# A change to a kernel

A Trainium2 kernel in raw Bass. Each change is traced through the code before it is run; then its result is given, and at the end why.

## The inputs

The reference program's inputs, by name, type and shape:

~~~text
L0_attn_x: float32 [2, 1024, 128]
L0_attn_miu_x: float32 [1, 1, 128]
L0_attn_lambda_: float32 [5, 1, 1, 128]
L0_attn_A_lora: float32 [128, 160]
L0_attn_B_lora: float32 [5, 32, 128]
L0_attn_td_miu: float32 [1, 1, 128]
L0_attn_td_A: float32 [128, 64]
L0_attn_td_B: float32 [64, 128]
L0_attn_u: float32 [2, 64]
L0_attn_Wr: float32 [128, 128]
L0_attn_Wk: float32 [128, 128]
L0_attn_Wv: float32 [128, 128]
L0_attn_Wg: float32 [128, 128]
L0_attn_Wo: float32 [128, 128]
L0_attn_gn_gamma: float32 [128]
L0_attn_gn_beta: float32 [128]
L0_ffn_router_w: float32 [128, 16]
L0_ffn_w1: float32 [16, 128, 256]
L0_ffn_b1: float32 [16, 256]
L0_ffn_w2: float32 [16, 256, 128]
L0_ffn_b2: float32 [16, 128]
L0_c: float32 [2, 128]
L0_wmod: float32 [128, 768]
L1_attn_Wq: float32 [128, 512]
L1_attn_Wk: float32 [128, 512]
L1_attn_Wv: float32 [128, 512]
L1_attn_Wo: float32 [512, 128]
L1_ffn_gate_w: float32 [8, 128]
L1_ffn_w1: float32 [8, 128, 704]
L1_ffn_w2: float32 [8, 704, 128]
L1_ffn_w3: float32 [8, 128, 704]
L1_c: float32 [2, 128]
L1_wmod: float32 [128, 768]
~~~

## The kernel

This version passes the check below. Parts that the changes do not touch are left out, as marked.

~~~python
from contextlib import ExitStack
import numpy as np
import concourse.bass as bass
from concourse import mybir
F32 = mybir.dt.float32
I32 = mybir.dt.int32
U32 = mybir.dt.uint32
ALU = mybir.AluOpType
ACT = mybir.ActivationFunctionType
AX = mybir.AxisListType
P = 128
BATCH, SEQ, C = 2, 1024, 128
CHUNKS = SEQ // P
TILES = BATCH * CHUNKS
LN_EPS = 1e-5
RW_HEADS, RW_DIM = 2, 64
# ... lines 17 to 19 left out
LEAF = 32
# ... lines 21 to 28 left out
GROUPS = HL_HEADS * HL_DIM // P
HPG = P // HL_DIM
GAMMA = 0.99
E1, E1_LIVE, F1 = 8, 4, 704
FULL1 = F1 // P
TAIL1 = F1 - FULL1 * P
T1 = 256
ROUTED1 = CHUNKS - 1
CAP1 = ROUTED1 * BATCH * P
TILES1 = 2 * ROUTED1 * BATCH * P // T1 + E1_LIVE - 1
ALL1 = TILES1 + E1_LIVE
SLOTS1 = E1_LIVE * CAP1 + (E1_LIVE - 1) * T1
PAY = C + 4
MAIN1 = FULL1 * P
EXPERT1 = 2 * F1 + (FULL1 + 1) * C
def shape_constants():
# ... lines 45 to 63 left out
    parts["pair"] = 2 * (row + SEQ * np.repeat(np.arange(BATCH), 2) - P) + np.tile(np.arange(2), BATCH)
# ... lines 65 to 69 left out
    at, cols = {}, 0
    for name, a in parts.items():
        at[name] = (cols, cols + a.shape[1])
        cols += a.shape[1]
    return at, np.concatenate([np.asarray(a, np.float32) for a in parts.values()], axis=1)
CONST_AT, _ = shape_constants()
CONST_COLS = max(b for _, b in CONST_AT.values())
def bass_adaln_stack(nc, t, out):
    ctx = ExitStack()
    with ctx:
        def sb(name, shape, dt=F32):
            return ctx.enter_context(nc.sbuf_tensor(name, shape, dt))
        def sem(name):
            return ctx.enter_context(nc.semaphore(name))
# ... lines 84 to 96 left out
        pair = ctx.enter_context(nc.psum_tensor("pair", [P, 1024], F32))
# ... lines 98 to 104 left out
        t["moe1_slots"] = nc.dram_tensor("moe1_slots", (SLOTS1, PAY), F32, kind="Internal").ap()
        t["moe1_out"] = nc.dram_tensor("moe1_out", (2 * BATCH * SEQ + T1, C), F32, kind="Internal").ap()
        t["moe1_w"] = nc.dram_tensor("moe1_w", (E1_LIVE, P, EXPERT1), F32, kind="Internal").ap()
        t["moe0_slots"] = nc.dram_tensor("moe0_slots", (SLOTS, PAY0), F32, kind="Internal").ap()
# ... lines 109 to 127 left out
        with nc.cleanup_on_exit():
            rwkv_phase(nc, t, const, x_bc, eps_pow, mod_col, mod_row, bank, pair, cst, W0T, s_w0, mv0, rstd0, W1, s_w1,
                       s_w2, sbw[:, 0], h_all, blank, s_fill, router, s_router, gate, s_gate)
        halves = [pair[:, 0:512], pair[:, 512:1024]]
        with nc.sbuf_tensor("hT_all", [P, TILES, P], F32) as hT_all:
# ... lines 133 to 135 left out
            with nc.cleanup_on_exit():
                layer1_phase(nc, t, const, x_sb, x_bc, eps_pow, sbw[:, 1], mod_col, mod_row, quad, bank, pair, cst,
# ... lines 138 to 153 left out
def setup_phase(nc, t, const, x_sb, eps_pow, mod_col, mod_row, sbw, bank, cst, W0T, s_w0, mv, rstd,
                blank):
    with ExitStack() as ctx:
        def sb(name, shape, dt=F32):
            return ctx.enter_context(nc.sbuf_tensor(name, shape, dt))
        def sem(name):
            return nc.alloc_semaphore(name)
# ... lines 161 to 178 left out
        stats = sb("stats", [P, TILES, 6])
        block = ctx.enter_context(nc.Block())
        @block.sync
        def _(sp):
# ... lines 183 to 185 left out
            for b in range(BATCH):
                sp.dma_start(x_sb[:, b * CHUNKS:(b + 1) * CHUNKS, :],
# ... lines 188 to 208 left out
        def _(dve):
# ... lines 210 to 216 left out
            for c in range(TILES):
                dve.bn_stats(stats[:, c, :], x_sb[:, c, :]).then_inc(s_stat, 1)
            dve.wait_ge(s_stat, TILES)
            for c in range(TILES):
                dve.bn_aggr(mv[:, c, :], stats[:, c, :]).then_inc(s_var, 1)
# ... lines 222 to 248 left out
        def _(pe):
            pe.wait_ge(s_silu, 3)
            pe.wait_ge(s_wmod, 16)
            for layer in range(2):
                for n, part in enumerate((0, 1, 3, 4)):
                    at = (layer * 4 + n) * 2
                    last = pe.matmul(bank[0][:, at:at + 2], wmod[:, layer, part * C:(part + 1) * C],
                                     silu_c[:, layer, :], start=True, stop=True)
            last.then_inc(s_cols, 1)
            for layer in range(2):
                for g, part in enumerate((2, 5)):
                    for b in range(BATCH):
                        at = (g * 2 + b) * C
                        pe.matmul(bank[1 + layer][:, at:at + C], silu_c[:, layer, b:b + 1].to_broadcast([P, P]),
                                  wmod[:, layer, part * C:(part + 1) * C], start=True, stop=True)
                for k, part in enumerate((3, 4)):
                    for b in range(BATCH):
                        at = (k * 2 + b) * C
                        last = pe.matmul(bank[3 + layer][:, at:at + C], silu_c[:, layer, b:b + 1].to_broadcast([P, P]),
                                         wmod[:, layer, part * C:(part + 1) * C], start=True, stop=True)
                last.then_inc(s_rows, 1)
def rwkv_phase(nc, t, const, x_bc, eps_pow, mod_col, mod_row, bank, pair, cst, W0T, s_w0, mv, rstd, W1, s_w1, s_w2, sbw,
               h_all, blank, s_fill, router, s_router, gate, s_gate1):
    with ExitStack() as ctx:
        def sb(name, shape, dt=F32):
            return ctx.enter_context(nc.sbuf_tensor(name, shape, dt))
        def sem(name):
            return nc.alloc_semaphore(name)
        N = BATCH * P
# ... lines 278 to 364 left out
        def mixed(f):
            at = N if f == 3 else 0
            return bank[(1, 2, 3, 0, 0)[f]][:, at:at + N]
        @block.sync
        def _(sp):
# ... lines 370 to 376 left out
            sp.dma_start(staged[:, :, 0:F1], w3).then_inc(s_w2, 16)
            sp.dma_start(staged[:, :, F1:F1 + TAIL1], w1[:, :, MAIN1:F1]).then_inc(s_w2, 16)
            sp.dma_start(staged[:, :, F1 + TAIL1:2 * F1], w1[:, :, 0:MAIN1]).then_inc(s_w2, 16)
            for e in range(E1_LIVE):
                sp.dma_start(t["moe1_w"][e, :, 2 * F1:2 * F1 + MAIN1].rearrange("p (f n) -> p f n", f=FULL1),
                             t["moe_w2"][e, 0:MAIN1, :].rearrange("(f p) n -> p f n", p=P)).then_inc(s_w2, 16)
            sp.dma_start(staged[0:TAIL1, :, 2 * F1 + MAIN1:],
                         t["moe_w2"][:, MAIN1:F1, :].rearrange("e p n -> p e n")).then_inc(s_w2, 16)
            sp.dma_start(staged[TAIL1:P, :, 2 * F1 + MAIN1:],
                         blank[TAIL1:P, 0:1, 0:C].to_broadcast([P - TAIL1, E1_LIVE, C])).then_inc(s_w2, 16)
            slots = t["moe1_slots"].rearrange("(q k p) n -> k p q n", k=2, p=P)
            for k in range(2):
                sp.dma_start(slots[k], blank[:, k:k + 1, :].to_broadcast([P, SLOTS1 // T1, PAY])).then_inc(s_fill, 16)
# ... lines 390 to 394 left out
        def steps(eng, front, step, tail):
            front()
            step(0, 0, True, False)
            for j in range(0, CHUNKS // 2 - 1):
                step(j * 2 + 1, 1, True, True)
                step(j * 2 + 2, 0, True, True)
            step(CHUNKS - 1, 1, False, True)
            for part in tail:
                part(CHUNKS - 1, 1)
        @block.vector
        def _(dve):
# ... lines 406 to 410 left out
            def norm(n):
                dve.tensor_copy(hT[:, :, 0:1], hT[:, :, P:P + 1]).then_inc(s_xn, 1)
                for b in range(BATCH):
                    dve.tensor_scalar(xn[:, b, :], x_bc[:, b, bass.ds(n, 1), :],
                                      mv[:, bass.ds(n + b * CHUNKS, 1), 0:1], rstd[:, bass.ds(n + b * CHUNKS, 1)],
# ... lines 416 to 441 left out
            def normalise(n, q):
# ... lines 443 to 471 left out
            def step(i, q, prepare, tail):
# ... lines 473 to 483 left out
                for m in lv:
# ... lines 485 to 492 left out
                    if tail and m == 0:
                        normalise(i - 1, 1 - q)
# ... lines 495 to 504 left out
                scores = pair[:, :].rearrange("p (u n) -> p u n", u=4)
# ... lines 506 to 524 left out
            steps(dve, front, step, (statistics, normalise, output, moe_input))
        @block.gpsimd
        def _(pool):
# ... lines 528 to 584 left out
            pool.wait_ge(s_iter, CHUNKS + 1)
        @block.scalar
        def _(act):
# ... lines 588 to 626 left out
            def step(i, q, prepare, tail):
# ... lines 628 to 650 left out
                scores = pair[:, :].rearrange("p (u n) -> p u n", u=4)
# ... lines 652 to 659 left out
        def _(pe):
# ... lines 661 to 707 left out
            def leaf_scores(slot, k_op, r_op):
                for u in range(4):
                    h, b = u // 2, u % 2
                    rows = slice(h * RW_DIM, (h + 1) * RW_DIM)
                    for k in range(4):
                        cols = slice(b * P + k * LEAF, b * P + (k + 1) * LEAF)
                        pe.matmul(pair[k * LEAF:(k + 1) * LEAF, u * 256 + slot * LEAF:u * 256 + (slot + 1) * LEAF],
                                  k_op[rows, cols], r_op[rows, cols], start=True, stop=True,
# ... lines 716 to 729 left out
            def step(i, q, prepare, tail):
# ... lines 731 to 740 left out
                for m in (1, 2, 3, 4):
# ... lines 742 to 751 left out
                    elif m == 2:
# ... lines 753 to 761 left out
                for b in range(BATCH):
                    for k in (0, 2):
                        s0 = b * P + k * LEAF
                        for h in range(RW_HEADS):
                            rows, at = slice(h * RW_DIM, (h + 1) * RW_DIM), (h * BATCH + b) * 256
                            pe.matmul(pair[k * LEAF:(k + 1) * LEAF, at + 224:at + 256],
                                      kl[5][rows, s0:s0 + LEAF], rl[5][rows, s0 + LEAF:s0 + 2 * LEAF], start=True,
                                      stop=True, tile_position=(h * RW_DIM, k * LEAF))
                for b in range(BATCH):
                    for h in range(RW_HEADS):
                        rows, at = slice(h * RW_DIM, (h + 1) * RW_DIM), (h * BATCH + b) * 256
                        last = pe.matmul(pair[0:64, at + 160:at + 224], kl[6][rows, b * P:b * P + 64],
# ... lines 774 to 809 left out
def expert_phase(nc, t, const, h_pay, bank, cst, router, s_router, gate, gate_rows, s_gate, yt, weight, s_back):
    with ExitStack() as ctx:
        def sb(name, shape, dt=F32):
            return ctx.enter_context(nc.sbuf_tensor(name, shape, dt))
        def sem(name):
            return nc.alloc_semaphore(name)
        GROUP = 4
        NG = TILES // GROUP
        DEPTH = len(bank)
        HALF = DEPTH // 2
# ... lines 820 to 845 left out
        hid = [sb(f"e_hid{k}", [P, 2, P]) for k in range(DEPTH)]
# ... lines 847 to 865 left out
        def _(sp):
            sp.wait_ge(s_zero, 3)
            slots = t["moe0_slots"].rearrange("(q p a) n -> q p (a n)", p=P, a=8)
            for q in range(FILLS):
                sp.dma_start(slots[q], zero[:, :, :].rearrange("p a n -> p (a n)")).then_inc(s_fill, 16)
# ... lines 871 to 931 left out
        def _(act):
# ... lines 933 to 941 left out
            for i in range(0, ROUNDS):
                for k in range(DEPTH):
                    act.wait_ge(e_up, i * DEPTH + (k + 1))
                    for f in range(2):
                        act.activation(hid[k][:, f, :], bank[k][:, f * P:(f + 1) * P], ACT.Gelu,
                                       bias=weights[k][:, 2 * F0 + f:2 * F0 + f + 1]).then_inc(e_gelu, 1)
        @block.vector
        def _(dve):
# ... lines 950 to 1004 left out
            for i in range(0, ROUNDS):
# ... lines 1006 to 1015 left out
                first, second = range(HALF), range(HALF, DEPTH)
                inputs(first)
                inputs(second)
                results(first)
                results(second)
        @block.tensor
        def _(pe):
            pe.sem_inc(e_y, DEPTH)
            pe.wait_ge(s_router, 16)
            def logits(g):
# ... lines 1026 to 1031 left out
            for g in range(NG):
# ... lines 1033 to 1035 left out
                if g:
                    logits(g - 1)
            logits(NG - 1).then_inc(s_logit, 1)
# ... lines 1039 to 1051 left out
            for i in range(0, ROUNDS):
# ... lines 1053 to 1065 left out
                def downs(half):
                    for k in half:
                        pe.wait_ge(e_gelu, i * (2 * DEPTH) + (2 * k + 2))
                        for f in range(2):
                            pe.matmul(down(k), hid[k][:, f, :], weights[k][:, F0 + f * P:F0 + (f + 1) * P],
# ... lines 1071 to 1074 left out
                first, second = range(HALF), range(HALF, DEPTH)
                transposes(first)
                ups(first)
                transposes(second)
                downs(first)
# ... lines 1080 to 1084 left out
def layer1_phase(nc, t, const, x_sb, x_bc, eps_pow, sbw, mod_col, mod_row, quad, bank, pair, cst, hT_all, W, s_w1, s_w2,
                 s_fill, gate_rows, yt, weight, s_back, out):
    with ExitStack() as ctx:
        def sb(name, shape, dt=F32):
            return ctx.enter_context(nc.sbuf_tensor(name, shape, dt))
        def sem(name):
            return nc.alloc_semaphore(name)
        PER = BATCH * GROUPS
        UNITS = CHUNKS * PER
        LAST = UNITS - PER
# ... lines 1095 to 1098 left out
        qk = [sb(f"h_qk{k}", [P, 2, P]) for k in range(PER)]
        vt = [sb(f"h_vt{k}", [P, P]) for k in range(PER)]
        kqt = [sb(f"h_kqt{k}", [P, 2, P]) for k in range(PER)]
        kg = [sb(f"h_kg{k}", [P, 2, P]) for k in range(PER)]
        masked = [sb(f"h_masked{k}", [P, HPG, 3 * P]) for k in range(4)]
        aT = [sb(f"h_aT{k}", [P, P]) for k in range(PER)]
        gT = [sb(f"h_gT{k}", [P, P]) for k in range(PER)]
        oT = [sb(f"h_oT{k}", [P, P]) for k in range(PER)]
        states = [sb(f"h_state{k}", [P, 3 * D]) for k in range(PER)]
        added = [sb(f"h_added{b}", [P, C]) for b in range(BATCH)]
        proj, token, left, right = pair[:, 0:512], pair[:, 512:1024], bank[4], bank[5]
        s_zero, s_hT, s_proj, s_qkv = sem("h_s_zero"), sem("h_s_hT"), sem("h_s_proj"), sem("h_s_qkv")
        s_tok, s_kqt, s_ng, s_outc = sem("h_s_tok"), sem("h_s_kqt"), sem("h_s_ng"), sem("h_s_outc")
# ... lines 1112 to 1145 left out
        s_gset = sem("g_s_gset")
# ... lines 1147 to 1157 left out
                                                  sem("r1_ohs"), sem("r1_cum"))
        r_rank, r_place, r_slot, r_gap, r_eg, r_cw = (sem("r1_rank"), sem("r1_place"), sem("r1_slot"), sem("r1_gap"),
                                                      sem("r1_eg"), sem("r1_cw"))
        r_pay, r_sent = sem("r1_pay"), [sem(f"r1_sent{q}") for q in range(2)]
        s_cnt, s_tab, s_table = sem("g_s_cnt"), sem("g_s_tab"), sem("g_s_table")
        NT, NB = ALL1, 3
        F = range(FULL1 + 1)
        wt = [sb(f"f_w{k}", [P, EXPERT1]) for k in range(NB)]
        xg = [sb(f"f_xg{k}", [P, 2, PAY]) for k in range(NB)]
        xT = [sb(f"f_xT{k}", [P, T1]) for k in range(2)]
        xT_last = sb("f_xT_last", [P, T1])
        sa = [sb(f"f_sa{k}", [P, T1]) for k in range(3)]
        hid = [sb(f"f_hid{k}", [P, FULL1 + 1, T1]) for k in range(2)]
        token_of = [sb(f"f_token{k}", [P, 2], U32) for k in range(2)]
        yg = [sb(f"f_y{k}", [P, 2, C]) for k in range(2)]
        y_last = sb("f_y_last", [P, BATCH, C])
# ... lines 1174 to 1180 stand in the diff
        f_turn, f_xT, f_up, f_sa, f_hid = sem("f_s_turn"), sem("f_s_xT"), sem("f_s_up"), sem("f_s_sa"), sem("f_s_hid")
# ... lines 1182 to 1188 stand in the diff
            return i + (k + d) // PER, (k + d) % PER
        def live(i, k, d, last=UNITS):
            return not isinstance(i, int) or 0 <= i * PER + k + d < last
        def upto(n, most):
            return min(n, most) if isinstance(n, int) else n
        def filled(i, k):
            return upto(i * PER + k + 2, UNITS + 3)
        def steps(eng, step):
            step(0, -2)
            step(0, -1)
            for i in range(2):
                for k in range(PER):
                    step(i, k)
            for n in range(0, CHUNKS - 3):
                for k in range(PER):
# ... lines 1204 to 1214 stand in the diff
            return n * len(F) + f
        def up_bank(n, f):
            return quad[:, block_of(n, f) % 4, :]
        def x_of(n):
            return xT[n % 2] if n < TILES1 else xT_last
        def entering(c, b):
# ... lines 1221 to 1227 stand in the diff
            def enter(c, b):
                pe.wait_ge(p_xn, c * BATCH + b + 1)
                pe.transpose(entering(c, b), pxn[:, b, :], cst("ident")).then_inc(p_turn, 1)
            for _ in range(9):
                pe.matmul(bank[2][:, 0:2 * P], cst("ident"), const[:, 0:2 * P], start=True, stop=True)
            for b in range(BATCH):
                enter(0, b)
            pe.wait_ge(p_hT, BATCH)
            pe.wait_ge(s_w1, 16 * 4)
            pe.sem_inc(s_qkv, 2)
            pe.sem_inc(s_kqt, 2)
            pe.sem_inc(s_ng, 3)
            pe.sem_inc(s_mask, 1)
            pe.sem_inc(s_gc, 1)
            pe.sem_inc(s_oc, 3)
            pe.sem_inc(s_ac, 1)
            def project(i, k):
                now = i * PER + k
                m, q = unit(i, k, 2)
                b, j = q // GROUPS, q % GROUPS
                cols = slice(j * P, (j + 1) * P)
# ... lines 1249 to 1251 left out
                if 0 <= i < CHUNKS - 1 and k in (4, 5):
# ... lines 1253 to 1255 left out
                pe.matmul(proj[:, 0:P], W["q"][:, cols], hT[b][:, :], start=True, stop=True)
                pe.matmul(proj[:, P:2 * P], W["k"][:, cols], hT[b][:, :], start=True, stop=True)
                pe.matmul(proj[:, 2 * P:3 * P], hT[b][:, :], W["v"][:, cols], start=True,
                          stop=True).then_inc(s_proj, 1)
            def token_major(i, k):
                now = i * PER + k
                pe.wait_ge(s_kqt, upto((now + 2) * 2, UNITS * 2 + 2))
                pe.wait_ge(s_ng, upto(now + 2, UNITS + 3))
                if k % GROUPS == 3 and live(i, k, -4):
                    pe.wait_ge(s_outc, i * BATCH + (k - 3) // GROUPS)
# ... lines 1266 to 1281 left out
                if last is not None:
                    last.then_inc(s_tok, 1)
            def products(i, k):
                now = i * PER + k
# ... lines 1286 to 1299 left out
                if last is not None:
                    last.then_inc(s_row, 1)
            def from_states(i, k):
                now = i * PER + k
                pe.wait_ge(s_gc, upto(now + 1, UNITS + 1))
                pe.wait_ge(s_oc, now + 1)
                if live(i, k, 0):
                    pe.wait_ge(s_st, now + 1)
                pe.nop(nofuse=True)
                if live(i, k, 0):
                    for h in H:
                        pe.matmul(left[head(h), 0:P], states[k][head(h), 2 * D:3 * D], qk[k][head(h), 1, :],
                                  start=True, stop=False, tile_position=(h * D, h * D), skip_group_check=True)
                if live(i, k, -2):
                    q = unit(i, k, -2)[1]
                    for part, of in ((2, aT[q][:, :]), (1, qk[q][:, 0, :])):
                        for h in H:
                            pe.matmul(left[head(h), P:2 * P], states[q][head(h), part * D:(part + 1) * D],
                                      of[head(h), :], start=(part == 2 and not live(i, k, 0)), stop=False,
                                      tile_position=(h * D, h * D), skip_group_check=True)
# ... lines 1320 to 1326 stand in the diff
                    for h in H:
                        pe.matmul(right[head(h), 0:P], states[k][head(h), 0:D], qk[k][head(h), 0, :], start=True,
                                  stop=False, tile_position=(h * D, h * D), skip_group_check=True)
            def rank(m):
                pe.wait_ge(r_ohs, m + 1)
                pe.wait_ge(r_cum, m * 2 + 1)
                pe.nop(nofuse=True)
                pe.matmul(right[:, 232:240], cst("before"), ohs[:, :, :].rearrange("p b e -> p (b e)"), start=False,
                          stop=False, skip_group_check=True)
                pe.matmul(right[:, 232:240], cst("ones"), cum[:, :, :].rearrange("p b e -> p (b e)"), start=False,
                          stop=True, skip_group_check=True).then_inc(r_rank, 1)
            def from_chunk(i, k):
                new, old = masked[(k - 1) % 4], masked[(k - 3) % 4]
                if live(i, k, 0):
                    for h in H:
                        last = pe.matmul(left[head(h), 0:P], vt[k][:, head(h)], new[:, h, P:2 * P], start=False,
                                         stop=True, tile_position=(0, h * D), skip_group_check=True)
                if live(i, k, -2):
                    q = unit(i, k, -2)[1]
                    for h in H:
                        pe.matmul(left[head(h), P:2 * P], vt[q][:, head(h)], new[:, h, 2 * P:3 * P], start=False,
                                  stop=False, tile_position=(0, h * D), skip_group_check=True)
                    for h in H:
                        last = pe.matmul(left[head(h), P:2 * P], kg[q][:, 1, head(h)], old[:, h, 0:P], start=False,
# ... lines 1351 to 1357 stand in the diff
                    for h in H:
                        last = pe.matmul(right[head(h), 0:P], kg[k][:, 0, head(h)], new[:, h, 0:P], start=False,
                                         stop=True, tile_position=(0, h * D), skip_group_check=True)
                if live(i, k, -2, LAST):
                    q = unit(i, k, -2)[1]
                    for h in H:
                        pe.matmul(right[head(h), P:P + 2 * D], kqt[q][:, 0, head(h)], kg[q][:, :, head(h)],
                                  start=False, stop=True, tile_position=(0, h * D), skip_group_check=True)
                    for h in H:
                        last = pe.matmul(right[head(h), P + 2 * D:P + 3 * D], kqt[q][:, 1, head(h)],
                                         vt[q][:, head(h)], start=False, stop=True, tile_position=(0, h * D),
                                         skip_group_check=True)
                if last is not None:
                    last.then_inc(s_right, 1)
            def step(i, k):
                if live(i, k, 2):
                    project(i, k)
                if live(i, k, 1) or live(i, k, -1) or live(i, k, -3):
                    token_major(i, k)
                if (i, k) == COUNT:
                    pe.wait_ge(r_cum, ROUTED1 * 2)
                    pe.matmul(proj[:, 3 * P:3 * P + E], cst("ones"), cum[:, 0, :], start=True,
                              stop=True).then_inc(s_cnt, 1)
                if live(i, k, 1) or live(i, k, -1) or live(i, k, -2):
                    products(i, k)
                if live(i, k, 0) or live(i, k, -2):
                    from_states(i, k)
                    from_chunk(i, k)
            steps(pe, step)
# ... lines 1387 to 1393 stand in the diff
                if n < TILES1:
                    pe.wait_ge(f_x[n % NB], n // NB * 16 + 16)
                else:
                    pe.wait_ge(r_h, CHUNKS * BATCH)
                for k in range(2):
                    rows = xg[n % NB][:, k, 0:C] if n < TILES1 else pays[(CHUNKS - 1) % 2][:, k, 0, 0:C]
                    last = pe.transpose(turned[:, k * P:(k + 1) * P], rows, cst("ident"))
                last.then_inc(f_turn, 1)
            def up(n, f):
                w = wt[n % NB]
                if f == 0:
                    pe.wait_ge(f_xT, min(n, TILES1) + 1)
                    pe.wait_ge(f_w[n % NB], n // NB * 16 + 16)
                if block_of(n, f) >= 4:
                    pe.wait_ge(f_hid, block_of(n, f) - 3)
                if f < FULL1:
                    pe.matmul(up_bank(n, f)[:, 0:T1], w[:, F1 + TAIL1 + f * P:F1 + TAIL1 + (f + 1) * P], x_of(n)[:, :],
                              start=True, stop=True)
                    pe.matmul(up_bank(n, f)[:, T1:2 * T1], w[:, f * P:(f + 1) * P], x_of(n)[:, :], start=True,
                              stop=True).then_inc(f_up, 1)
                else:
                    pe.matmul(up_bank(n, f)[:, 0:T1], w[:, MAIN1:F1 + TAIL1], x_of(n)[:, :], start=True,
                              stop=True).then_inc(f_up, 1)
# ... lines 1417 to 1422 stand in the diff
                    cols = slice(k * P, (k + 1) * P)
# ... lines 1424 to 1430 stand in the diff
                up(n, 0)
                up(n, 1)
                if n:
                    down(n - 1)
                up(n, 2)
                up(n, 3)
                if n < TILES1:
                    turn(n + 1)
                up(n, 4)
                up(n, 5)
            down(NT - 1)
        @block.scalar
        def _(act):
            act.sem_inc(s_x, BATCH)
            def enter(c, b):
                act.wait_ge(p_turn, c * BATCH + b + 1)
                act.activation(hT_all[:, b * CHUNKS + c, :], entering(c, b), ACT.Identity, bias=mod_col[:, 1, 0, b:b + 1],
# ... lines 1448 to 1450 left out
            def step(i, k):
                now = i * PER + k
# ... lines 1453 to 1467 left out
                                   scale=cst("decay_inv")[:, 0:1]).then_inc(s_kqt, 1)
                if live(i, k, -1):
                    q = unit(i, k, -1)[1]
                    act.wait_ge(s_tok, filled(i, k))
                    act.activation(kg[q][:, 1, :], token[:, 2 * P:3 * P], ACT.Copy, scale=-1.0).then_inc(s_ng, 1)
                if k % GROUPS == 2 and live(i, k, -3):
                    m, q = unit(i, k, -3)
                    b = q // GROUPS
                    act.wait_ge(s_tok, filled(i, k))
                    act.wait_ge(s_x, m * BATCH + (b + 1))
                    act.activation(added[b][:, :], token[:, 3 * P:4 * P], ACT.Copy,
                                   scale=cst("decay_out")[:, 0:1]).then_inc(s_outc, 1)
                if live(i, k, 0):
                    act.wait_ge(s_left, now + 1)
                    act.activation(gT[k][:, :], left[:, 0:P], ACT.Copy).then_inc(s_gc, 1)
                if live(i, k, -2):
# ... lines 1484 to 1490 stand in the diff
                act.wait_ge(r_gap, m + 1)
                act.activation(eg[:, :], gap[:, :], ACT.Exp).then_inc(r_eg, 1)
            steps(act, step)
            act.activation(warm[:, :], cst("ones")[:, 0:1], ACT.Silu)
            def turn(n):
                act.wait_ge(f_turn, n + 1)
                act.activation(x_of(n)[:, :], turned, ACT.Copy).then_inc(f_xT, 1)
            def silu(n, f):
                g = block_of(n, f)
                act.wait_ge(f_up, g + 1)
                if g >= 3:
                    act.wait_ge(f_hid, g - 2)
                if f < FULL1:
                    act.activation(sa[g % 3][:, :], up_bank(n, f)[:, 0:T1], ACT.Silu).then_inc(f_sa, 1)
                else:
                    act.activation(sa[g % 3][0:TAIL1, :], up_bank(n, f)[TAIL1:P, 0:T1], ACT.Silu).then_inc(f_sa, 1)
            turn(0)
            for n in range(NT):
                for f in F:
                    silu(n, f)
                    if f == 3 and n < TILES1:
                        turn(n + 1)
                if n == LATE:
                    weigh(CHUNKS - 1)
        @block.vector
# ... lines 1516 to 1521 stand in the diff
            dve.sem_inc(s_st, PER)
            def join(c):
                for g in (range(1) if c == 0 else range(1, 1 + BATCH)):
                    dve.wait_ge(s_back[g], 16)
                for b in range(BATCH):
                    dve.scalar_tensor_tensor(out=yt_bc[:, b, c, :], in0=yt_bc[:, b, c, :],
                                             scalar=weight[:, b * CHUNKS + c:b * CHUNKS + c + 1],
                                             in1=mod_row[:, 0, 1, b, :], op0=ALU.mult, op1=ALU.mult).then_inc(p_scaled, 1)
                dve.wait_ge(p_scaled, c * BATCH + BATCH)
                dve.tensor_tensor(x_bc[:, :, c, :], x_bc[:, :, c, :], yt_bc[:, :, c, :], ALU.add).then_inc(p_added, 1)
                dve.wait_ge(p_added, c + 1)
                for b in range(BATCH):
                    dve.bn_stats(pst[:, b, :], x_bc[:, b, c, :]).then_inc(p_st, 1)
                dve.wait_ge(p_st, c * 4 + 2)
                for b in range(BATCH):
                    dve.bn_aggr(pmv[:, b, :], pst[:, b, :]).then_inc(p_st, 1)
# ... lines 1538 to 1546 left out
            def stats(m):
# ... lines 1548 to 1554 left out
            def normalise(m):
# ... lines 1556 to 1567 left out
            def logits(m):
# ... lines 1569 to 1571 left out
            def top2(m, count=True):
# ... lines 1573 to 1598 left out
            def slots(m):
                dve.wait_ge(r_place, m * 2 + 1)
                dve.tensor_reduce(place_of[:, :], place[:, :, :, :].rearrange("p b k e -> p (b k) e"), AX.X,
                                  ALU.add).then_inc(r_place, 1)
                dve.tensor_tensor(cum[:, 0, :], cum[:, 1, :], ohs[:, 1, :], ALU.add).then_inc(r_cum, 1)
                dve.wait_ge(r_place, m * 2 + 2)
                if m >= 2:
                    dve.wait_ge(r_sent[m % 2], m // 2 * 64)
                dve.tensor_copy(slots_of[m % 2][:, :], place_of[:, :]).then_inc(r_slot, 1)
            def weights(m):
                pay = pays[m % 2]
                dve.wait_ge(r_eg, m + 1)
                dve.tensor_scalar(den[:, :], eg[:, :], 1.0, None, ALU.add).then_inc(r_cw, 1)
                dve.wait_ge(r_cw, m * 3 + 1)
                dve.reciprocal(pay[:, :, 0, C + 1], den[:, :]).then_inc(r_cw, 1)
                dve.wait_ge(r_cw, m * 3 + 2)
                dve.tensor_tensor(pay[:, :, 1, C + 1], eg[:, :], pay[:, :, 0, C + 1], ALU.mult).then_inc(r_cw, 1)
            def step(i, k):
                now = i * PER + k
                if live(i, k, -1):
# ... lines 1619 to 1625 stand in the diff
                    q = unit(i, k, -3)[1]
                    dve.scalar_tensor_tensor(out=states[q][:, :], in0=states[q][:, :], scalar=GAMMA ** P,
                                             in1=right[:, P:P + 3 * D], op0=ALU.mult, op1=ALU.add).then_inc(s_st, 1)
# ... lines 1629 to 1637 stand in the diff
                if live(i, k, 1) or live(i, k, -1):
                    dve.wait_ge(s_row, now + 2)
                    dve.tensor_tensor(masked[k % 4][:, :, a * P:z * P], quad[:, :, a * P:z * P],
                                      cst("causal")[:, None, a * P:z * P].to_broadcast([P, HPG, (z - a) * P]),
                                      ALU.mult).then_inc(s_mask, 1)
                if 0 <= i < CHUNKS - 1 and k == 1:
# ... lines 1644 to 1650 stand in the diff
                dve.tensor_scalar(cnt_i[:, :], proj[0:1, 3 * P:3 * P + E], float(T1 - 1), None, ALU.add).then_inc(s_tab, 1)
                dve.wait_ge(s_tab, 1)
                dve.tensor_scalar(cnt_i[:, :], cnt_i[:, :], 8, None, ALU.logical_shift_right).then_inc(s_tab, 1)
                dve.wait_ge(s_tab, 2)
                dve.tensor_copy(ends[:, :], cnt_i[:, :]).then_inc(s_tab, 1)
                dve.wait_ge(s_tab, 3)
                dve.scalar_tensor_tensor(out=ntile[:, :], in0=cst("iota16")[0:1, 0:E], scalar=-float(CAP1 // T1),
                                         in1=ends[:, :], op0=ALU.mult, op1=ALU.add).then_inc(s_tab, 1)
                dve.wait_ge(s_tab, 4)
                dve.tensor_tensor_scan(ends[:, :], cst("ones")[0:1, 0:E], ntile[:, :], 0.0, ALU.mult,
                                       ALU.add).then_inc(s_tab, 1)
                dve.wait_ge(s_tab, 5)
                dve.tensor_tensor(le[:, :, :], ends[:, None, :].to_broadcast([1, TILES1, E]),
                                  cst("iota_tile")[0:1, :, None].to_broadcast([1, TILES1, E]), ALU.is_le).then_inc(s_tab, 1)
                dve.wait_ge(s_tab, 6)
                dve.tensor_reduce(te[:, :], le[:, :, :], AX.X, ALU.add).then_inc(s_tab, 1)
# ... lines 1667 to 1672 left out
                dve.scalar_tensor_tensor(out=rt[:, :], in0=te[:, :], scalar=float(CAP1 // T1), in1=bt[:, :], op0=ALU.mult,
# ... lines 1674 to 1677 left out
                dve.tensor_scalar(row_of[:, :], rt[:, :], float(T1), None, ALU.mult).then_inc(s_table, 1)
            steps(dve, step)
            z = CHUNKS - 1
            stats(z)
            normalise(z)
            def gate_in(n, f):
# ... lines 1684 to 1687 left out
                if f < FULL1:
                    dve.tensor_tensor(hid[n % 2][:, f, :], sa[g % 3][:, :], up_bank(n, f)[:, T1:2 * T1], ALU.mult)\
                        .then_inc(f_hid, 1)
                else:
                    dve.tensor_tensor(hid[n % 2][0:TAIL1, f, :], sa[g % 3][0:TAIL1, :], up_bank(n, f)[0:TAIL1, 0:T1],
                                      ALU.mult).then_inc(f_hid, 1)
            def result(n):
                for k in range(2):
                    dve.wait_ge(f_down, n * 2 + k + 1)
                    if n < TILES1:
                        if k == 0 and n >= 2:
                            dve.wait_ge(f_sent[n % 2], n // 2 * 32)
                        dve.tensor_scalar(yg[n % 2][:, k, :], acc[k], xg[n % NB][:, k, C + 1:C + 2], None, ALU.mult)\
                            .then_inc(f_y, 1)
                    elif n == TILES1:
                        dve.tensor_scalar(y_last[:, k, :], acc[k], cw[:, k, 0:1], None, ALU.mult).then_inc(f_y, 1)
                    else:
                        e = n - TILES1
                        dve.wait_ge(f_y, (n - 1) * 2 + k + 1)
                        dve.scalar_tensor_tensor(out=y_last[:, k, :], in0=acc[k], scalar=cw[:, k, e:e + 1],
# ... lines 1708 to 1720 left out
            for n in range(NT):
# ... lines 1722 to 1725 left out
                for f in range(2, FULL1 + 1):
                    gate_in(n, f)
                if n == LATE - 1:
                    logits(z)
                    top2(z, False)
# ... lines 1731 to 1733 left out
            for b in range(BATCH):
                dve.wait_ge(f_y, (NT - 1) * 2 + b + 1)
                dve.tensor_tensor(y_last[:, b, :], y_last[:, b, :], mod_row[:, 1, 1, b, :], ALU.mult).then_inc(f_last, 1)
            for b in range(BATCH):
                dve.wait_ge(f_last, b + 1)
                dve.tensor_tensor(x_sb[:, b * CHUNKS + z, :], x_sb[:, b * CHUNKS + z, :], y_last[:, b, :], ALU.add)\
                    .then_inc(f_last, 1)
        @block.gpsimd
        def _(pool):
# ... lines 1743 to 1751 left out
            def add(i, b):
                n = i * BATCH + (b + 1)
                pool.wait_ge(s_outc, n)
# ... lines 1755 to 1767 left out
                    pool.wait_ge(r_h, m * BATCH + (b + 1))
                    pool.tensor_tensor(gprod[:, b, :, :], gate_rows[:, :, :],
                                       pays[m % 2][:, b, 0:1, 0:C].to_broadcast([P, E, C]), ALU.mult).then_inc(r_gl, 1)
            def payload(m):
                pay = pays[m % 2]
                pool.wait_ge(r_h, m * BATCH + BATCH)
                pool.nop(nofuse=True)
                pool.tensor_copy(pay[:, :, 1, 0:C], pay[:, :, 0, 0:C]).then_inc(r_pay, 1)
                pool.tensor_scalar(pay[:, :, :, C], pay[:, :, :, C], float(4 * P), None, ALU.add).then_inc(r_pay, 1)
            def ready(m):
                pool.wait_ge(r_pay, m * 2 + 2)
                pool.wait_ge(r_slot, m + 1)
                pool.wait_ge(r_cw, m * 3 + 3)
                pool.nop(nofuse=True)
            def send(m, b, k):
                pay, slot = pays[m % 2], slots_of[m % 2]
# ... lines 1784 to 1794 stand in the diff
            for q in range(2):
                pool.tensor_scalar(pays[q][:, :, :, C], cst("pair").rearrange("p (b k) -> p b k", b=BATCH),
                                   float(2 * P * (q - 1)), None, ALU.add).then_inc(s_gset, 1)
            pool.wait_ge(s_gset, 4)
            spread(0)
            for b in range(BATCH):
                fetch(0, b)
            pool.wait_ge(s_fill, 32)
            def chunk(i, first=2, last=False):
                if first >= 2:
                    ready(i - 2)
                    send(i - 2, 0, 0)
                    pool.wait_ge(s_proj, i * PER + 4)
                    send(i - 2, 0, 1)
                if first >= 1:
                    add(i - 1, 1)
                if not last:
                    spread(i + 1)
                    pool.wait_ge(s_proj, i * PER + GROUPS)
                    fetch(i + 1, 0)
                if first >= 1:
                    deviation(i - 1)
                if first >= 2:
                    send(i - 2, 1, 0)
# ... lines 1819 to 1829 stand in the diff
            for n in range(0, CHUNKS - 3):
# ... lines 1831 to 1837 stand in the diff
                pool.wait_ge(f_x[n % NB], n // NB * 16 + 16)
                if n >= 1:
                    pool.wait_ge(f_sent[(n - 1) % 2], (n + 1) // 2 * 32)
                pool.tensor_copy(token_of[n % 2][:, :], xg[n % NB][:, :, C]).then_inc(f_tok, 1)
            def scatter(n):
                pool.wait_ge(f_tok, n + 1)
                for k in range(2):
                    pool.wait_ge(f_y, n * 2 + k + 1)
                    pool.indirect_dma_start(out=t["moe1_out"], out_offset=bass.IndirectOffsetOnAxis(
                        ap=token_of[n % 2][:, k:k + 1], axis=0), in_=yg[n % 2][:, k, :], in_offset=None)\
                        .then_inc(f_sent[n % 2], 16)
            for n in range(TILES1):
                tokens(n)
                scatter(n)
                if n == 0:
                    products(z)
            for b in range(BATCH):
                part = slice(b * CHUNKS, b * CHUNKS + ROUTED1)
                pool.wait_ge(f_back[b], 16)
                pool.tensor_tensor(back[b][:, :, 0, :], back[b][:, :, 0, :], back[b][:, :, 1, :], ALU.add)\
                    .then_inc(f_sum, 1)
                pool.wait_ge(f_sum, b * 3 + 1)
                pool.tensor_tensor(back[b][:, :, 0, :], back[b][:, :, 0, :],
                                   mod_row[:, 1, 1, b:b + 1, :].to_broadcast([P, ROUTED1, C]), ALU.mult).then_inc(f_sum, 1)
                pool.wait_ge(f_sum, b * 3 + 2)
                pool.tensor_tensor(x_sb[:, part, :], x_sb[:, part, :], back[b][:, :, 0, :], ALU.add).then_inc(f_sum, 1)
        @block.sync
        def _(sp):
# ... lines 1866 to 1873 left out
            def load(n):
                row = sp.value_load(row_of[0:1, n:n + 1], min_val=0, max_val=SLOTS1 - T1)
# ... lines 1876 to 1878 left out
                sp.dma_start(xg[n % NB][:, :, :], t["moe1_slots"][bass.ds(row, T1), :]
                             .rearrange("(k p) n -> p k n", p=P)).then_inc(f_x[n % NB], 16)
            weights(0)
            for q in range(2):
                sp.wait_ge(r_sent[q], (ROUTED1 + 1 - q) // 2 * 64)
# ... lines 1884 to 1894 left out
            for b in range(BATCH):
                sp.dma_start(back[b][:, :, :, :], results[b][:, 0:ROUTED1, :, :]).then_inc(f_back[b], 16)
            rows = out.rearrange("b (c p) n -> b p c n", p=P)
            for b in range(BATCH):
                sp.wait_ge(f_sum, b * 3 + 3)
                sp.dma_start(rows[b][:, 0:ROUTED1, :], x_sb[:, b * CHUNKS:b * CHUNKS + ROUTED1, :]).then_inc(f_out, 16)
            for b in range(BATCH):
                sp.wait_ge(f_last, BATCH + b + 1)
                sp.dma_start(rows[b][:, ROUTED1, :], x_sb[:, b * CHUNKS + ROUTED1, :]).then_inc(f_out, 16)
            sp.wait_ge(f_out, 64)
# ... lines 1905 to 1952 left out
~~~

## The check

Each version is built for the chip and then run in the instruction-level simulator with its race detector on. The run must end, and the outputs must be finite and agree with the reference within bounds. A version can fail by a data race, a semaphore race, a deadlock, NaN or inf, wrong values, a read of memory that it has not written, or a refusal by the build. The simulator fills memory that was never written with NaN and refuses most reads of bytes that still belong to an earlier tile. The race detector takes semaphore waits and drains, with what follows from them, as order. Queue order serves between TensorE's matmuls and transposes, except in the row-tile case below; on another engine it does not order a compute instruction's write after an earlier compute instruction's read, whatever the distance. It also counts as data races, when nothing orders them, two engines on one PSUM bank and 32-partition quadrant, reads included; two matmuls from different row tiles of one tiling mode into one bank and quadrant; and two Pool instructions in which different Q7 cores both read or both write the same 16 partitions, the cores being counted from each operand's start partition. A wait on an engine's compute instruction covers its earlier compute instructions. Most reads of SBUF or PSUM bytes last written under another tensor's name are refused, padding included.

## Change 1, to the kernel above

~~~diff
--- before.py
+++ after.py
@@ -1174,7 +1174,7 @@
         cw = sb("f_cw", [P, BATCH, E])
         back = [yt[:, 0:ROUTED1 * 2, :].rearrange("p (c k) n -> p c k n", k=2), sb("f_back1", [P, ROUTED1, 2, C])]
         warm = sb("f_warm", [P, 1])
-        turned = pair[:, 512:512 + T1]
+        turned = pair[:, 0:T1]
         acc = [bank[4][:, 0:P], bank[5][:, 0:P]]
         f_x = [sem(f"f_s_x{k}") for k in range(NB)]
         f_w = [sem(f"f_s_w{k}") for k in range(NB)]
@@ -1182,7 +1182,7 @@
         f_down, f_y, f_tok, f_cw = sem("f_s_down"), sem("f_s_y"), sem("f_s_tok"), sem("f_s_cw")
         f_sent = [sem(f"f_s_sent{k}") for k in range(2)]
         f_back = [sem(f"f_s_back{b}") for b in range(BATCH)]
-        f_sum, f_last, f_out = sem("f_s_sum"), sem("f_s_last"), sem("f_s_out")
+        f_sum, f_last, f_out, f_blank = sem("f_s_sum"), sem("f_s_last"), sem("f_s_out"), sem("f_s_blank")
         block = ctx.enter_context(nc.Block())
         hT_bc = hT_all[:, :, :].rearrange("p (b c) n -> p b c n", b=BATCH)
         def unit(i, k, d):
@@ -1204,11 +1204,13 @@
                     step(n + 2, k)
             for k in range(PER + 3):
                 step(CHUNKS - 1, k)
-        def routed(i, k, at):
-            if k % PER != at:
-                return None
-            m = i + k // PER - (2 if at == 0 else 1)
-            return m if 0 <= m < ROUTED1 else None
+        USUAL = {"stats": 3, "normalise": 4, "logits": 5, "top2": 6, "rank": 7, "slots": PER}
+        LATEST = {"stats": 3, "normalise": 3, "logits": 4, "top2": 4, "rank": 5, "slots": 6}
+        def routed(i, k, part):
+            for m in (i - 2, i - 1, i):
+                if 0 <= m < ROUTED1 and (i - 1 - m) * PER + k == (LATEST if m == ROUTED1 - 1 else USUAL)[part]:
+                    return m
+            return None
         def head(h):
             return slice(h * D, (h + 1) * D)
         def block_of(n, f):
@@ -1221,7 +1223,7 @@
             return bank[b][:, 0:P] if c == 0 else proj[:, 3 * P:4 * P]
         def enters(i, k):
             return (i + 1, k - 3) if k in (3, 4) and 0 <= i < CHUNKS - 1 else None
-        COUNT = (CHUNKS - 1, PER + 1)
+        COUNT = (CHUNKS - 1, PER - 1)
         LATE = 3
         @block.tensor
         def _(pe):
@@ -1320,7 +1322,7 @@
                 if live(i, k, 0):
                     pe.wait_ge(s_ac, now + 1)
                     pe.wait_ge(s_st, upto(now + 6, UNITS))
-                    m = routed(i, k, 0)
+                    m = routed(i, k, "slots")
                     if m is not None:
                         pe.wait_ge(r_place, m * 2 + 1)
                     pe.nop(nofuse=True)
@@ -1351,7 +1353,7 @@
                                          stop=True, tile_position=(0, h * D), skip_group_check=True)
                 last.then_inc(s_left, 1)
                 last = None
-                m = routed(i, k, 7)
+                m = routed(i, k, "rank")
                 if m is not None:
                     rank(m)
                 if live(i, k, 0):
@@ -1387,7 +1389,6 @@
             pe.wait_ge(s_mask, UNITS + 3)
             pe.wait_ge(s_ac, UNITS + 1)
             pe.wait_ge(s_oc, UNITS + 3)
-            pe.wait_ge(s_outc, CHUNKS * BATCH)
             pe.wait_ge(r_place, (ROUTED1 - 1) * 2 + 1)
             def turn(n):
                 pe.wait_ge(f_xT, n)
@@ -1417,6 +1418,8 @@
             def down(n):
                 w = wt[n % NB]
                 pe.wait_ge(f_hid, block_of(n + 1, 0))
+                if n == 0:
+                    pe.wait_ge(f_blank, 2)
                 for k in range(2):
                     if n:
                         pe.wait_ge(f_y, (n - 1) * 2 + k + 1)
@@ -1424,7 +1427,7 @@
                     for f in range(FULL1):
                         pe.matmul(acc[k], hid[n % 2][:, f, cols], w[:, 2 * F1 + f * C:2 * F1 + (f + 1) * C],
                                   start=(f == 0), stop=False)
-                    pe.matmul(acc[k], hid[n % 2][0:TAIL1, FULL1, cols], w[0:TAIL1, 2 * F1 + MAIN1:], start=False,
+                    pe.matmul(acc[k], hid[n % 2][:, FULL1, cols], w[:, 2 * F1 + MAIN1:], start=False,
                               stop=True).then_inc(f_down, 1)
             turn(0)
             for n in range(NT):
@@ -1484,7 +1487,7 @@
                     q = unit(i, k, -2)[1]
                     act.wait_ge(s_left, now + 1)
                     act.activation(oT[q][:, :], left[:, P:2 * P], ACT.Copy).then_inc(s_oc, 1)
-                m = routed(i, k, 7)
+                m = routed(i, k, "rank")
                 if m is not None:
                     weigh(m)
             def weigh(m):
@@ -1516,6 +1519,8 @@
         def _(dve):
             for k in range(PER):
                 dve.memset(states[k][:, :], 0.0).then_inc(s_zero, 1)
+            for q in range(2):
+                dve.memset(hid[q][TAIL1:P, FULL1, :], 0.0).then_inc(f_blank, 1)
             dve.memset(lg[:, :, :], -3.0e38).then_inc(s_zero, 1)
             dve.tensor_copy(cum[:, 0, :], cst("base4")).then_inc(s_zero, 1)
             dve.wait_ge(s_zero, PER + 2)
@@ -1619,7 +1624,7 @@
                     q = unit(i, k, -1)[1]
                     dve.wait_ge(s_right, now)
                     dve.tensor_tensor(aT[q][:, :], right[:, 0:P], cst("decay_row"), ALU.mult).then_inc(s_ac, 1)
-                m = routed(i, k, 0)
+                m = routed(i, k, "slots")
                 if m is not None:
                     ranked(m)
                 if live(i, k, -3, LAST):
@@ -1629,9 +1634,10 @@
                 if m is not None:
                     slots(m)
                     weights(m)
-                for at, part in ((3, stats), (4, normalise), (5, logits), (6, top2)):
-                    m = routed(i, k, at)
-                    if m is not None:
+                close = routed(i, k, "normalise") == ROUTED1 - 1 or routed(i, k, "top2") == ROUTED1 - 1
+                for name, part in (("stats", stats), ("normalise", normalise), ("logits", logits), ("top2", top2)):
+                    m = routed(i, k, name)
+                    if m is not None and (name == "stats" or not close):
                         part(m)
                 a = 0 if live(i, k, 1) else 2
                 z = 3 if live(i, k, -1) else 2
@@ -1644,7 +1650,11 @@
                     join(i + 1)
                 if 0 <= i < CHUNKS - 1 and k == 2:
                     centred(i + 1)
-                if (i, k) == (CHUNKS - 1, PER):
+                if close:
+                    for name, part in (("normalise", normalise), ("logits", logits), ("top2", top2)):
+                        if routed(i, k, name) is not None:
+                            part(ROUTED1 - 1)
+                if (i, k) == COUNT:
                     table()
             def table():
                 dve.wait_ge(s_cnt, 1)
@@ -1784,11 +1794,6 @@
                 pool.indirect_dma_start(out=t["moe1_slots"], out_offset=bass.IndirectOffsetOnAxis(
                     ap=slot[:, b * 2 + k:b * 2 + k + 1], axis=0), in_=pay[:, b, k, :], in_offset=None)\
                     .then_inc(r_sent[m % 2], 16)
-            def send_all(m):
-                ready(m)
-                for b in range(BATCH):
-                    for k in range(2):
-                        send(m, b, k)
             for q in range(2):
                 pool.memset(pays[q][:, :, :, :], 0.0).then_inc(s_gset, 1)
             pool.wait_ge(s_gset, 2)
@@ -1819,11 +1824,19 @@
                 if first >= 1:
                     products(i - 1)
                     payload(i - 1)
+                if last:
+                    send(i - 2, 1, 1)
+                    ready(i - 1)
+                    for k in range(2):
+                        send(i - 1, 0, k)
                 add(i, 0)
                 if not last:
                     pool.wait_ge(s_proj, i * PER + 2 * GROUPS)
                     fetch(i + 1, 1)
-                if first >= 2:
+                if last:
+                    for k in range(2):
+                        send(i - 1, 1, k)
+                elif first >= 2:
                     send(i - 2, 1, 1)
             chunk(0, 0)
             chunk(1, 1)
@@ -1831,7 +1844,6 @@
                 chunk(n + 2)
             z = CHUNKS - 1
             chunk(z, 2, True)
-            send_all(z - 1)
             add(z, 1)
             deviation(z)
             def tokens(n):
~~~

### Trace

1. Hunks in order.
- `turned` moves from the token bank of `pair` to `pair[:, 0:T1]`, the `proj` bank.
- Semaphore `f_blank` is added.
- `routed` takes a part name, with `USUAL` and `LATEST` tables.
- `COUNT` moves from (7, 9) to (7, 7).
- PE `from_states` and `from_chunk` use the new names.
- PE loses `wait_ge(s_outc, 16)` before the expert loop.
- `down(0)` waits for `f_blank` 2, and the tail matmul contracts 128 rows instead of 64.
- ACT `weigh` uses "rank". DVE memsets `hid[q][64:128, 5, :]`.
- DVE moves `slots`/`weights`, defers parts under `close`, and runs `table` at COUNT.
- Pool drops `send_all` and sends chunk 6 inside `chunk(7, 2, True)`.

2. Constants. `GROUPS` and two batches give PER = 8, UNITS = 64. F1 = 704, so FULL1 = 5, TAIL1 = 64, MAIN1 = 640. `P + 3 * D` must stay below 232, which agrees with D = 32.

3. Does `routed` keep the ordinary schedule? For m = 0: stats (1,3), normalise (1,4), logits (1,5), top2 (1,6), rank (1,7), slots (2,0), as before. For m = 5: rank (6,7), slots (7,0). For m = 6: stats and normalise (7,3), logits and top2 (7,4), rank (7,5), slots (7,6). At k = 8 to 10 nothing matches, so m = 6 is not repeated. No step matches two chunks.

4. Does the deferral drop or double a part? At (7,3) `stats` runs in the loop, and `normalise` is skipped there and run under `if close`. At (7,4) both `logits` and `top2` are run under it. Each runs once, in order. The tail already calls `stats(z)` then `normalise(z)`, and `logits(z)` then `top2(z, False)`, with no step between. Their inner waits are in lines left out.

5. Deadlock through Pool in chunk 7? `ready(5)` needs DVE (7,0). `s_proj` 60 is PE (7,1), since a project at now gives count now + 3. `add(6,1)` needs `s_outc` 14, from ACT (7,2). DVE `stats(6)` at (7,3) can then go. `deviation(6)` follows with no wait on a later step visible. `normalise(6)` raises `r_h` to 14, which `products(6)` and `payload(6)` need; `logits(6)` at (7,4) follows the products. `send(5,1,0)` and `send(5,1,1)` add no wait. `ready(6)` needs `r_pay` 14, from Pool's own `payload(6)`, and `r_slot` 7 and `r_cw` 21, from DVE (7,6). That chain runs forward.

6. Does DVE (7,6) wait on something behind it? `ranked(6)` needs PE `rank(6)` at (7,5), which needs `r_ohs` 7 and `r_cum` 13, taken from `top2(6)` at (7,4). `weights(6)` needs `r_eg` 7 from ACT `weigh(6)` at the end of (7,5), which needs `r_gap` 7. Where `gap` is written is left out; previously ACT waited one step after top2, and it still does. `slots(6)` waits `r_sent[0]` 192, the sends of chunks 0, 2, 4, all earlier.

7. `add(7,0)` now comes behind the first two sends of chunk 6. Who needs it early? ACT at (7,6) waits `s_x` 15 and at (7,10) waits 16. `act.sem_inc(s_x, BATCH)` gives 2, so these need 13 and 14 adds, ending at `add(6,1)`, ahead of `ready(6)`. Only `stats(z)`, after the steps, needs the last two. No cycle.

8. Rank in PSUM. At (7,5) unit 61 is live, so `right[head(h), 0:P]` with `start=True` clears the bits in all four quadrants of the bank before `rank(6)` writes 232:240 without start. First overwrites, second adds. At (7,6) PE waits `r_place` 13 before the next `start=True`, and `ranked` precedes it on DVE. The values and the bank order hold.

9. The count matmul at (7,7) writes the `proj` bank. Can an engine still be reading `proj`? The last project is at now = 61. PE `token_major(7,7)` waits `s_kqt` min(130, 130); the ACT kqt copy for unit 63 is at now = 62, so that wait covers ACT's earlier reads. `r_cum` 14 comes from `slots(6)` on DVE at now = 62, covering DVE up to there. The exact `proj` reads are in lines left out, but both engines' step 61 is behind these waits. `cum[:, 0]` then holds all seven chunks.

10. `table()` waits for `s_cnt` at DVE (7,7). PE issues the count before `products(7,7)`, and DVE's mask there needs `s_row` 65 from those products. PE's needs are ACT (7,6) (`s_outc` 15), DVE (7,6) and, for the products, `s_ac` 64 from the `aT` that opens DVE (7,7). That closes without a loop.

11. `turned` in the `proj` bank against the table's read of `proj[0:1, 3P:3P+E]`: same bank and quadrant, so an order is needed. DVE mask increments run for now = -1 to 64, 66 of them, plus PE's 1: 67 = UNITS + 3. The last is in step (7,8), after `table()`. PE's `wait_ge(s_mask, UNITS + 3)` before `turn(0)` therefore covers it. Later turns wait `f_xT`.

12. The removed `s_outc` 16 covered ACT's token read at (7,10). Is anything else left open by its loss? `turned` no longer uses the token bank, and the bank has no later writer printed. `left` reads by ACT end at now = 65, covered by `s_oc` 67 (64 + 3). `right` reads by DVE end with `aT`, `s_ac` 65. `acc` in banks 4 and 5 stays protected.

13. The tail matmul reads `hid[q][64:128, 5, 0:256]`. The memsets cover exactly these bytes of both buffers, under the name `hid`; `gate_in` writes 0:64 only. `f_blank` 2 is waited for in `down(0)`, and later downs follow on PE. A DVE SBUF memset starting at partition 64 leaves 64 partitions, and the operands both have 128 rows.

14. Are weight rows 64:128 of that column block written? `staged[TAIL1:P, :, 2 * F1 + MAIN1:]` receives `blank`. The load into `wt` is left out; `up` uses `w[:, ...]` on all rows, and this fill serves only rows a whole-tile load would read. If that load were limited, a read of memory that it has not written would follow, but nothing printed says so. With hid zero there, the sum is unchanged.

15. Send totals: chunks 0, 2, 4, 6 give `r_sent[0]` 256 and 1, 3, 5 give 192, which `sp` waits for. `slots(6)`'s wait at 192 precedes the sends of 6, so increments cannot mix.

16. Buffers moved with chunk 6: `eg` is rewritten by ACT at (7,5) after `r_gap` 7, raised on DVE behind `weights(5)` at (7,0). `gap` is rewritten by `top2(6)` after `weights(5)` had waited `r_eg` 6. `cum[:, 0]` is changed by `slots(6)` after `r_place` 13, hence after PE's rank.

17. Weighing. No fault followed from printed lines. The riskiest new access is `turned` sharing the bank that `table()` reads; `pe.wait_ge(s_mask, UNITS + 3)` closes it. The remaining risk lies in the unseen weight load and inner waits. The forecast is a pass.

Verdict before the run: it passes the check (chance of passing: 86 in 100).

### Result

The version passed the check.

## Why change 1 passed

A near version failed with a data race:

~~~text
RaceCondition: Serialization hazard (Pool instruction with Q7 core 4 writing SBUF partitions 64-79 then Pool instruction with Q7 core 0 writing SBUF partitions 64-79): the earlier instruction is Pool instruction #222 and engine Pool is only synchronized with Pool instructions through #221 when the current instruction issues; two Q7 cores both reading, or both writing, the same 16 SBUF partitions at the same time can corrupt data and hang the Pool engine (seen on trn2 hardware). Make the Pool engine wait for the earlier instruction's completion before it issues the current one.
Earlier instruction:
[cut]
~~~

From that version to this one:

~~~diff
--- before.py
+++ after.py
@@ -1520,4 +1520,6 @@
             for k in range(PER):
                 dve.memset(states[k][:, :], 0.0).then_inc(s_zero, 1)
+            for q in range(2):
+                dve.memset(hid[q][TAIL1:P, FULL1, :], 0.0).then_inc(f_blank, 1)
             dve.memset(lg[:, :, :], -3.0e38).then_inc(s_zero, 1)
             dve.tensor_copy(cum[:, 0, :], cst("base4")).then_inc(s_zero, 1)
@@ -1795,5 +1797,4 @@
             for q in range(2):
                 pool.memset(pays[q][:, :, :, :], 0.0).then_inc(s_gset, 1)
-                pool.memset(hid[q][TAIL1:P, FULL1, :], 0.0).then_inc(f_blank, 1)
             pool.wait_ge(s_gset, 2)
             for q in range(2):
~~~

The place most easily broken is the zeroing of rows 64 to 127 of `hid`, needed because the tail matmul now contracts all 128 rows.

In the near version these memsets stood on Pool, in the loop with `pool.memset(pays[q][:, :, :, :], 0.0)`, and the only wait, `pool.wait_ge(s_gset, 2)`, came after the loop. The message states the rule: two Q7 cores must not both write the same 16 partitions without a wait for the earlier instruction. Cores are counted from the operand's start partition. The `pays` memset starts at 0, so core 4 writes 64-79; the `hid` memset starts at `TAIL1` = 64, so core 0 writes 64-79. The buffers differ, but the partitions are shared. The message cuts off the instructions, but core 4 first and core 0 second fits `pays[q]` followed by `hid[q]`, likely q = 0.

This version has `dve.memset(hid[q][TAIL1:P, FULL1, :], 0.0).then_inc(f_blank, 1)`, so no Pool core writes those rows. The two remaining `pays` memsets both start at 0, giving each core the same partitions. `pe.wait_ge(f_blank, 2)` in `down(0)` orders both memsets before the first tail matmul; later ones follow on PE.

On a chip. No chip run of this version is shown, and a pass in the simulator leaves that open.

The trace in hindsight. The forecast was right. Step 13 decided the new read: the bytes, the name and `f_blank` 2 are correct, and it names the engine as DVE, but it does not ask what the same memset on Pool would have met. Step 11 recounts correctly: 66 mask increments plus 1 make 67 = `UNITS + 3`.

Steps 4, 5, 6, 7, 9, 14 and 16 rest partly on left-out lines. Step 16 has `gap` "rewritten by `top2(6)`", which step 6 had called left out. The pass settles, for the simulator, the doubts on `wt` rows 64 to 127 and the inner waits.

To carry over. When a memset of a partition range that does not start at 0 is added, check its engine. On Pool, count the Q7 cores from its start partition and look for a wait against neighbouring Pool writes of the same partitions, even in another buffer.
